# Recurrent attention, convolutions and feed-forward layer, then a Fourier-mixing layer

A Trainium2 kernel in Tile, and a series of changes to it. Each change is traced through the code, then its result is given.

`layer0` runs generators (`project`, `scan`, `attend_and_convolve`, `convolve_time`, `open_feed`, `feed_forward`) over 64 chunks of 128 channels by 512 time steps, and `in_turn` interleaves the stages of two batches. Matmuls accumulate in PSUM tiles two banks wide or one, VectorE and ScalarE move the results to SBUF, and intermediate activations pass through DRAM tiles such as `x2d`, `tod` and `x4`. `layer1` then transforms along time with DFT matrices, mixes the modes and inverts, adding the moving average. Tile derives the waits from each tile's accesses and hands out slots per tag, while `tc.manual_schedule` keeps TensorE in the written order. `prepare` folds the layer-norm vectors once into `cgr`, `fix` and `tb_all`, using short-lived scratch tiles.

## The inputs

The reference program's inputs, by name, type and shape:

~~~text
x: float32 [4, 512, 128, 64]
L0_conv_ln_attn_g: float32 [8192]
L0_conv_ln_attn_b: float32 [8192]
L0_conv_ln_freq_g: float32 [8192]
L0_conv_ln_freq_b: float32 [8192]
L0_conv_ln_time_g: float32 [8192]
L0_conv_ln_time_b: float32 [8192]
L0_conv_Wk: float32 [8192, 64]
L0_conv_Wv: float32 [8192, 64]
L0_conv_Wr: float32 [8192, 64]
L0_conv_Wo: float32 [64, 8192]
L0_conv_w_decay: float32 [64]
L0_conv_freq_W: float32 [64, 64, 3]
L0_conv_freq_b: float32 [64]
L0_conv_time_W: float32 [8192, 1, 3]
L0_conv_time_b: float32 [8192]
L0_conv_time_ln_g: float32 [8192]
L0_conv_time_ln_b: float32 [8192]
L0_conv_ffn_W1: float32 [64, 256]
L0_conv_ffn_b1: float32 [256]
L0_conv_ffn_W2: float32 [256, 64]
L0_conv_ffn_b2: float32 [64]
L1_conv_w_real: float32 [64, 128, 128]
L1_conv_w_imag: float32 [64, 128, 128]
~~~

## The kernel

This version passes the check below.

~~~python
from contextlib import ExitStack
import numpy as np
import concourse.bass as bass
import concourse.tile as tile
from concourse import mybir
from concourse.masks import make_identity
from concourse._compat import with_exitstack
F32 = mybir.dt.float32
AF = mybir.ActivationFunctionType
ALU = mybir.AluOpType
PSUM = bass.MemoryType.PSUM
DRAM = bass.MemoryType.DRAM
P = 128
T = 512
NF = 128
H = 64
D = NF * H
NCH = D // P
SL = 512
NS = D // SL
NPR = NCH // 2
NT = T // P
S = 64
FF = 4 * H
M = 128
KMA = 25
HALO = KMA // 2
MODES = np.concatenate([np.arange(0, M, 2), np.arange(1, M, 2)])
EPS = 1e-5
G1, B1, G2, B2, G3, B3, TB, G4, B4, W0, W1, W2 = range(12)
@with_exitstack
def conv_seq_kernel(
    ctx: ExitStack,
    tc: tile.TileContext,
    x: bass.AP,
    xt: bass.AP,
    vecs: bass.AP,
    wkvr: bass.AP,
    wo: bass.AP,
    wdec: bass.AP,
    wconv: bass.AP,
    fbias: bass.AP,
    w1: bass.AP,
    fb1: bass.AP,
    w2: bass.AP,
    fb2: bass.AP,
    wri: bass.AP,
    dft: bass.AP,
    dfte: bass.AP,
    idft: bass.AP,
    avg: bass.AP,
    avgh: bass.AP,
    out: bass.AP,
):
    B = x.shape[0]
    dram = ctx.enter_context(tc.tile_pool(name="dram", bufs=1, space=DRAM))
    x4 = [dram.tile([T, D], F32, tag=f"x4_{b}", name=f"x4_{b}") for b in range(B)]
    layer0(tc, dram, x, xt, vecs, wkvr, wo, wdec, wconv, fbias, w1, fb1, w2, fb2, x4)
    layer1(tc, x4, wri, dft, dfte, idft, avg, avgh, out)
@with_exitstack
def layer0(ctx, tc, dram, x, xt, vecs, wkvr, wo, wdec, wconv, fbias, w1, fb1, w2, fb2, x4):
    nc = tc.nc
    B = x.shape[0]
    x2d = [dram.tile([NCH, P, T], F32, tag=f"x2_{b}", name=f"x2_{b}") for b in range(B)]
    tod = [dram.tile([NCH, P, T], F32, tag=f"to_{b}", name=f"to_{b}") for b in range(B)]
    cgd = dram.tile([NCH, 2, P], F32, tag="cgd", name="cgd")
    const = ctx.enter_context(tc.tile_pool(name="const", bufs=1))
    fr = ctx.enter_context(tc.tile_pool(name="fr", bufs=3))
    bk = ctx.enter_context(tc.tile_pool(name="bk", bufs=2))
    rowp = ctx.enter_context(tc.tile_pool(name="rowp", bufs=1))
    tiny = ctx.enter_context(tc.tile_pool(name="tiny", bufs=2))
    ps_a = ctx.enter_context(tc.tile_pool(name="ps_a", bufs=1, space=PSUM))
    ps_c = ctx.enter_context(tc.tile_pool(name="ps_c", bufs=1, space=PSUM))
    ps_s = ctx.enter_context(tc.tile_pool(name="ps_s", bufs=1, space=PSUM))
    ps_m = ctx.enter_context(tc.tile_pool(name="ps_m", bufs=1, space=PSUM))
    ps_p = ctx.enter_context(tc.tile_pool(name="ps_p", bufs=1, space=PSUM))
    def two(pool, tag):
        return pool.tile([P, 2, SL], F32, tag=tag, name=tag)
    ident = const.tile([P, P], F32, name="ident")
    make_identity(nc, ident)
    mhalf = const.tile([P, NT], F32, name="mhalf")
    nc.gpsimd.memset(mhalf, -0.5)
    ones = const.tile([P, 32], F32, name="ones")
    nc.gpsimd.memset(ones, 1.0)
    pick = const.tile([P, 2], F32, name="pick")
    nc.gpsimd.memset(pick, 0.0)
    for q in range(4):
        nc.gpsimd.memset(pick[32 * q : 32 * q + 1, q % 2 : q % 2 + 1], 1.0 / D)
    onesd = const.tile([P, 1], F32, name="onesd")
    nc.gpsimd.memset(onesd, 1.0 / D)
    def load(name, src):
        t = const.tile(list(src.shape), F32, name=name)
        nc.scalar.dma_start(t, src)
        return t
    vec = load("vec", vecs)
    wc_sb = load("wc_sb", wconv)
    dec = load("dec", wdec)
    fb_sb = load("fb_sb", fbias)
    w1_sb = load("w1_sb", w1)
    fb1_sb = load("fb1_sb", fb1)
    w2_sb = load("w2_sb", w2)
    fb2_sb = load("fb2_sb", fb2)
    sel = const.tile([P, 2, 2, S], F32, name="sel")
    for k in range(2):
        for i in range(2):
            nc.vector.tensor_copy(sel[:, k, i, :], ident[:, k * S : (k + 1) * S])
    nc.scalar.activation(dec, dec, AF.Exp)
    nc.scalar.activation(dec, dec, AF.Exp, scale=-1.0)
    decb = const.tile([P, T], F32, name="decb")
    nc.vector.tensor_copy(decb, dec.to_broadcast([P, T]))
    cgr = const.tile([P, NPR, H], F32, name="cgr")
    at_one = const.tile([P, 2], F32, name="at_one")
    nc.vector.tensor_reduce(at_one[:, 0:1], ident.rearrange("p (q k) -> p q k", k=32)[:, :, 1], mybir.AxisListType.X, ALU.add)
    nc.vector.tensor_scalar(at_one[:, 1:2], at_one[:, 0:1], -1.0, 1.0, ALU.mult, ALU.add)
    tb_all = const.tile([P, NCH], F32, name="tb_all")
    fix = const.tile([P, NCH, 2], F32, name="fix")
    def prepare():
        both = rowp.tile([P, SL], F32, tag="rg", name="both")[:, 0:P].rearrange("p (k c) -> p k c", k=2)
        pc = two(ps_c, "c")
        for k, v in ((0, G2), (1, B2)):
            o = pc[:, k, :]
            nc.tensor.matmul(o[:, 0:NCH], lhsT=wc_sb[:, 0:P], rhs=vec[:, v, :], start=True, stop=True)
            nc.tensor.matmul(
                o[0:H, 1:NCH], lhsT=wc_sb[H:P, P:], rhs=vec[H:P, v, 0 : NCH - 1], start=False, stop=True,
                skip_group_check=True,
            )
            nc.tensor.matmul(
                o[H:P, 0 : NCH - 1], lhsT=wc_sb[0:H, P:], rhs=vec[0:H, v, 1:NCH], start=False, stop=True,
                skip_group_check=True,
            )
        nc.vector.tensor_scalar_mul(both[:, 0, :], pc[:, 0, 0:NCH], -1.0)
        nc.vector.tensor_scalar(both[:, 1, :], pc[:, 1, 0:NCH], fb_sb, None, ALU.add)
        pg = two(ps_c, "c")
        nc.tensor.transpose(pg[:, 0, 0:P], both.rearrange("p k c -> p (k c)"), ident)
        cgt = rowp.tile([P, SL], F32, tag="state", name="cgt")[:, 0:P]
        nc.vector.tensor_copy(cgt, pg[:, 0, 0:P])
        for k in range(2):
            nc.scalar.dma_start(cgd[:, k, :], cgt[k * NCH : (k + 1) * NCH, :])
        cg4 = cgd.rearrange("(i j) k (h m) -> h j k i m", j=2, h=2)
        for h in range(2):
            for j in range(2):
                q = 32 * (2 * h + j)
                nc.scalar.dma_start(cgr[q : q + 2, :, :], cg4[h, j])
        t01 = rowp.tile([P, SL], F32, tag="rg", name="t01")[:, 0:P].rearrange("p (k c) -> p k c", k=2)
        t0, t1 = t01[:, 0, :], t01[:, 1, :]
        nc.vector.tensor_tensor(t0, vec[:, W0, :], vec[:, B3, :], ALU.mult)
        nc.vector.tensor_tensor(t1, vec[:, W1, :], vec[:, B3, :], ALU.mult)
        nc.vector.tensor_tensor(t1, t1, t0, ALU.add)
        nc.vector.tensor_scalar_mul(fix[:, :, 0], t1, -1.0)
        nc.vector.tensor_scalar_mul(fix[:, :, 1], t0, -1.0)
        nc.vector.tensor_tensor(tb_all, vec[:, W2, :], vec[:, B3, :], ALU.mult)
        nc.vector.tensor_tensor(tb_all, tb_all, t1, ALU.add)
        nc.vector.tensor_tensor(tb_all, tb_all, vec[:, TB, :], ALU.add)
        for k in (W0, W1, W2):
            nc.vector.tensor_tensor(vec[:, k, :], vec[:, k, :], vec[:, G3, :], ALU.mult)
    sums = {}
    def rsqrt(rs, var):
        nc.gpsimd.tensor_scalar(rs, var, EPS, None, ALU.add)
        nc.gpsimd.tensor_tensor(rs, rs, mhalf, ALU.pow)
    def cols(name):
        return tiny.tile([P, NT], F32, tag=name, name=name)
    def spread(ps, col):
        for t in range(NT):
            nc.tensor.matmul(
                ps[:, t * P : (t + 1) * P], lhsT=col[:, t : t + 1].to_broadcast([P, P]), rhs=ident,
                start=True, stop=True,
            )
    def add_up(st, i, pair, squares, first, last):
        for j in range(2):
            for k, src in ((0, pair), (1, squares)):
                q = 2 * j + k
                nc.tensor.matmul(
                    st[32 * q : 32 * q + 32, :], lhsT=ones, rhs=src[:, j, :],
                    start=first, stop=last,
                )
    def finish(st, bank, tag):
        s_sb = rowp.tile([P, SL], F32, tag="s", name="s_sb")
        nc.scalar.copy(s_sb, st)
        yield CHAIN
        pm = bank()
        for t in range(NT):
            nc.tensor.matmul(
                pm[:, 2 * t : 2 * t + 2], lhsT=s_sb[:, t * P : (t + 1) * P], rhs=pick,
                start=True, stop=True,
            )
        me = tiny.tile([P, NT, 2], F32, tag=f"me{tag}", name="me")
        nc.vector.tensor_copy(me.rearrange("p t k -> p (t k)"), pm[:, 0 : 2 * NT])
        return me[:, :, 0], me[:, :, 1]
    def moments(mean, square, tag):
        var, rs, mrs = cols(f"var{tag}"), cols(f"rs{tag}"), cols(f"mrs{tag}")
        nc.vector.tensor_tensor(var, mean, mean, ALU.mult)
        nc.vector.tensor_tensor(var, square, var, ALU.subtract)
        rsqrt(rs, var)
        nc.vector.tensor_tensor(mrs, mean, rs, ALU.mult)
        return rs, mrs
    def rows(bank, a, b, names):
        both = rowp.tile([P, 2, SL], F32, tag=names, name=names)
        for k, col in enumerate((a, b)):
            pb = bank()
            spread(pb, col)
            nc.scalar.copy(both[:, k, :], pb)
            yield CHAIN
        return both[:, 0, :], both[:, 1, :]
    def pair_of(row):
        return row.unsqueeze(1).to_broadcast([P, 2, SL])
    def load_x(b, i):
        xp = fr.tile([P, 2, SL], F32, tag="xp", name="xp")
        nc.sync.dma_start(xp, xt[b, 2 * i : 2 * i + 2].rearrange("c p t -> p c t"))
        return xp
    def c_bank():
        return two(ps_c, "c")
    def of_a():
        return two(ps_a, "a")[:, 0, :]
    def of_p():
        return ps_p.tile([P, SL], F32, tag="p", name="p")
    projected = {}
    scanned = {}
    carried = {}
    causal = {}
    scale = {}
    opened = {}
    begin = {}
    free_s = [True]
    held = [False]
    def project(b):
        pa = two(ps_m, "m") if b == 1 else two(ps_a, "a")
        held[0] = b == 1
        if b == 0:
            psum_w = two(ps_m, "m")
            psum_q = ps_p.tile([P, SL], F32, tag="p", name="psum_q")
            st = ps_s.tile([P, SL], F32, tag="s", name="st")
        else:
            stt = rowp.tile([P, NT, NS, 6], F32, tag="stt", name="stt")
        waiting = None
        for i in range(NPR):
            first, last = i == 0, i == NPR - 1
            if b == 0:
                wq = two(fr, "x1")[:, :, 0 : 4 * S + 1]
            else:
                both = fr.tile([P, 2, 4 * S + SL], F32, tag="wx", name="both", bufs=2)
                wq, xk = both[:, :, 0 : 4 * S], both[:, :, 4 * S :]
            nc.sync.dma_start(wq[:, :, 0 : 4 * S], wkvr[2 * i : 2 * i + 2].rearrange("c p s -> p c s"))
            xp = load_x(b, i)
            if b == 0:
                nc.gpsimd.memset(wq[:, :, 4 * S :], 1.0)
                for j in range(2):
                    c = 2 * i + j
                    at = dict(start=c == 0, stop=c == NCH - 1)
                    w = wq[:, j, :]
                    nc.tensor.matmul(psum_w[:, 0, 0:2], lhsT=w[:, 0:P], rhs=vec[:, G1 : B1 + 1, c], **at)
                    nc.tensor.matmul(psum_w[0:S, 1, 0:2], lhsT=w[:, P : P + S], rhs=vec[:, G1 : B1 + 1, c], **at)
                    nc.tensor.matmul(psum_q[S:P, 0 : S + 1], lhsT=w[:, P + S : P + 2 * S], rhs=w[:, P + S :], **at)
                sq1 = bk.tile([P, 2, SL], F32, tag="sq", name="sq1")
                nc.scalar.activation(sq1, xp, AF.Square)
                if waiting is not None:
                    add_up(st, *waiting, i == 1, False)
                waiting = i, xp, sq1
            else:
                s, h = i // 2, i % 2 * 2
                nc.sync.dma_start(
                    xk, x[b, h * P : (h + 2) * P, s * SL : (s + 1) * SL].rearrange("(t p) d -> p t d", p=P)
                )
                for t in range(2):
                    nc.vector.bn_stats(stt[:, h + t, s, :], xk[:, t, :])
            for j in range(2):
                w = wq[:, j, 0 : 3 * S]
                nc.vector.tensor_scalar_mul(w, w, vec[:, G1, 2 * i + j : 2 * i + j + 1])
            for j in range(2):
                for k in range(2):
                    nc.tensor.matmul(
                        pa[:, k, :], lhsT=wq[:, j, k * P : (k + 1) * P], rhs=xp[:, j, :],
                        start=first and j == 0, stop=last and j == 1,
                    )
                yield 1.0
        if b == 0:
            add_up(st, *waiting, False, True)
        kvrg = rowp.tile([P, 2, SL], F32, tag="kvrg", name="kvrg")
        nc.scalar.copy(kvrg, pa)
        held[0] = False
        if b == 0:
            projected[b] = kvrg, st, psum_w, psum_q
        else:
            projected[b] = kvrg, stt
    def scan(b):
        kvrg, *left = projected.pop(b)
        bank = of_p if b == 1 else of_a
        rs, sq = cols("rs1"), cols("sq1")
        mean = cols("mean1")
        var = cols("var1")
        if b == 0:
            st, psum_w, psum_q = left
            m1, s1 = yield from finish(st, bank, 1)
            nc.vector.tensor_copy(mean, m1)
            nc.vector.tensor_copy(sq, s1)
            nc.vector.tensor_tensor(var, mean, mean, ALU.mult)
            nc.vector.tensor_tensor(var, sq, var, ALU.subtract)
        else:
            stt, = left
            mv = tiny.tile([P, NT, 2], F32, tag="mv", name="mv")
            for t in range(NT):
                nc.vector.bn_aggr(mv[:, t, :], stt[:, t, :, :])
            nc.vector.tensor_copy(mean, mv[:, :, 0])
            nc.vector.tensor_tensor(sq, mean, mean, ALU.mult)
            nc.vector.tensor_tensor(sq, sq, mv[:, :, 1], ALU.add)
            nc.vector.tensor_copy(var, mv[:, :, 1])
        rsqrt(rs, var)
        if b == 0:
            w_sb = const.tile([P, 2, 2], F32, name="w_sb")
            nc.vector.tensor_copy(w_sb[:, 0, :], psum_w[:, 0, 0:2])
            nc.vector.tensor_copy(w_sb[0:S, 1, :], psum_w[0:S, 1, 0:2])
            pw = bank()
            for q, (k, n) in enumerate(((0, P), (1, P), (0, S))):
                nc.tensor.matmul(
                    pw[:, 2 * q : 2 * q + 2], lhsT=sel[0:n, k, :, :].rearrange("p i s -> p (i s)"),
                    rhs=w_sb[0:n, q // 2, :], start=True, stop=True,
                )
            gw = sums["gw"] = const.tile([P, 3], F32, name="gw")
            bw = sums["bw"] = const.tile([P, 3], F32, name="bw")
            pw3 = pw[:, 0:6].rearrange("p (q k) -> p q k", k=2)
            nc.vector.tensor_scalar_mul(gw, pw3[:, :, 0], -1.0)
            nc.vector.tensor_copy(bw, pw3[:, :, 1])
            qo = sums["qo"] = const.tile([P, S + 1], F32, name="qo")
            nc.vector.tensor_copy(qo[S:P, 0:S], psum_q[S:P, 0:S])
            nc.vector.tensor_scalar_mul(qo[S:P, S:], psum_q[S:P, S : S + 1], 1.0 / D)
        gw, bw, qo = sums["gw"], sums["bw"], sums["qo"]
        rb, mb = yield from rows(bank, rs, mean, "rm3")
        if b == 0:
            kv = two(fr, "x1")
        else:
            kv = fr.tile([P, 2, 4 * S + SL], F32, tag="wx", name="kv", bufs=2)[:, :, 0:SL]
        for k in range(2):
            pk = bank()
            nc.tensor.matmul(
                pk, lhsT=sel[:, k, :, :].rearrange("p i s -> p (i s)"), rhs=kvrg[:, 0, :],
                start=True, stop=True,
            )
            nc.vector.scalar_tensor_tensor(kv[:, k, :], mb, gw[:, k : k + 1], pk, ALU.mult, ALU.add)
            nc.vector.tensor_tensor(kv[:, k, :], kv[:, k, :], rb, ALU.mult)
            yield CHAIN
        pr = bank()
        nc.tensor.matmul(
            pr, lhsT=sel[0:S, 0, :, :].rearrange("p i s -> p (i s)"), rhs=kvrg[0:S, 1, :],
            start=True, stop=True,
        )
        rg = rowp.tile([P, SL], F32, tag="rg", name="rg")
        nc.vector.scalar_tensor_tensor(rg, mb, gw[:, 2:3], pr, ALU.mult, ALU.add)
        nc.vector.tensor_tensor(rg, rg, rb, ALU.mult)
        nc.scalar.activation(rg, rg, AF.Sigmoid, bias=bw[:, 2:3])
        nc.vector.tensor_scalar(kv[:, 1, :], kv[:, 1, :], bw[:, 1:2], None, ALU.add)
        nc.vector.scalar_tensor_tensor(kv[:, 0, :], kv[:, 0, :], bw[:, 0:1], kv[:, 1, :], ALU.add, ALU.mult)
        state = rowp.tile([P, SL], F32, tag="state", name="state")
        nc.vector.tensor_tensor_scan(state, decb, kv[:, 0, :], 0.0, ALU.mult, ALU.add)
        rst = rowp.tile([P, SL], F32, tag="rst", name="rst", bufs=2)
        nc.vector.tensor_tensor(rst, rg, state, ALU.mult)
        yield CHAIN
        pq = bank()
        nc.tensor.matmul(pq[S:P, :], lhsT=qo[S:P, 0:S], rhs=rst[S:P, :], start=True, stop=True)
        hs = rowp.tile([P, SL], F32, tag="rg", name="hs")
        nc.vector.scalar_tensor_tensor(hs[S:P, :], kvrg[S:P, 1, :], 2.0, pq[S:P, :], ALU.mult, ALU.add)
        nc.vector.tensor_tensor(hs[S:P, :], hs[S:P, :], rst[S:P, :], ALU.mult)
        yield CHAIN
        pe = bank()
        for t in range(NT):
            tt = slice(t * P, (t + 1) * P)
            nc.tensor.matmul(pe[:, t : t + 1], lhsT=rst[S:P, tt], rhs=qo[S:P, S:], start=True, stop=True)
            nc.tensor.matmul(pe[:, NT + t : NT + t + 1], lhsT=hs[S:P, tt], rhs=onesd[S:P, :], start=True, stop=True)
        mean2 = cols("mean2")
        nc.vector.tensor_tensor(mean2, pe[:, 0:NT], mean, ALU.add)
        nc.vector.tensor_tensor(sq, pe[:, NT : 2 * NT], sq, ALU.add)
        rs, mrs = moments(mean2, sq, 2)
        scanned[b] = rst, rs, mrs
        yield CHAIN
    def attend_and_convolve(b):
        rst, rs, mrs = scanned.pop(b)
        rb, mb = yield from rows(of_a, rs, mrs, "rm")
        nc.vector.tensor_scalar(mb, mb, at_one[:, 1:2], at_one[:, 0:1], ALU.mult, ALU.add)
        st = ps_s.tile([P, SL], F32, tag="s", name="st")
        free_s[0] = False
        x1s, zs, ws, waiting = {}, {}, {}, {}
        def attend(i):
            xp = load_x(b, i)
            wo_sb = fr.tile([P, P], F32, tag="wo", name="wo_sb")
            nc.sync.dma_start(wo_sb, wo[:, i, :])
            at = two(ps_a, "a")
            for j in range(2):
                js = slice(j * S, (j + 1) * S)
                nc.tensor.matmul(at[:, j, :], lhsT=wo_sb[js, :], rhs=rst[js, :], start=True, stop=True)
            x1 = x1s[i] = fr.tile([P, 2, SL], F32, tag="x1", name="x1")
            nc.vector.tensor_tensor(x1, at, xp, ALU.add)
            z = fr.tile([P, 2, SL], F32, tag="z", name="z", bufs=4)
            for j in range(2):
                zs[2 * i + j] = z[:, j, :]
            nc.vector.tensor_tensor(z, x1, pair_of(rb), ALU.mult)
        def scaled(i):
            wcs = fr.tile([P, 2, P + H], F32, tag="wcs", name="wcs")
            for j in range(2):
                c = 2 * i + j
                ws[c] = wcs[:, j, :]
                nc.scalar.mul(wcs[:, j, :], wc_sb, vec[:, G2, c : c + 1])
        def convolve(i):
            cv = c_bank() if i % 2 or held[0] else two(ps_m, "m")
            for h in range(2):
                for j in range(2):
                    q = 32 * (2 * h + j)
                    nc.tensor.matmul(
                        cv[h * H : (h + 1) * H, j, :], lhsT=cgr[q : q + 2, i, :], rhs=mb[q : q + 2, :],
                        start=True, stop=False,
                    )
            for j in range(2):
                c = 2 * i + j
                if c > 0:
                    nc.tensor.matmul(cv[0:H, j, :], lhsT=ws[c - 1][H:P, P:], rhs=zs[c - 1][H:P, :], start=False,
                                     stop=False)
                if c < NCH - 1:
                    nc.tensor.matmul(cv[H:P, j, :], lhsT=ws[c + 1][0:H, P:], rhs=zs[c + 1][0:H, :], start=False,
                                     stop=False)
            for j in range(2):
                c = 2 * i + j
                nc.tensor.matmul(cv[:, j, :], lhsT=ws[c][:, 0:P], rhs=zs[c], start=False, stop=True)
            nc.scalar.activation(cv, cv, AF.Gelu_apprx_tanh)
            x2 = two(bk, "x2")
            nc.vector.tensor_tensor(x2, cv, x1s.pop(i), ALU.add)
            nc.gpsimd.dma_start(x2d[b][2 * i : 2 * i + 2].rearrange("c p t -> p c t"), x2)
            sq2 = bk.tile([P, 2, SL], F32, tag="sq", name="sq2")
            nc.scalar.activation(sq2, x2, AF.Square)
            for c in (2 * i - 2, 2 * i - 1):
                zs.pop(c, None)
                ws.pop(c, None)
            if i + 2 < NPR:
                scaled(i + 2)
            waiting[i] = x2, sq2
        for i in range(2):
            scaled(i)
        for i in range(NPR + 3):
            if i < NPR:
                attend(i)
                yield 1.0
            if 1 < i < NPR + 2:
                convolve(i - 2)
                yield 5.0
            if i > 2:
                add_up(st, i - 3, *waiting.pop(i - 3), i == 3, i == NPR + 2)
                yield 1.0
        begin[attend_and_convolve], free_s[0] = b + 1, True
        mean3, sq3 = yield from finish(st, of_a, 3)
        carried[b] = moments(mean3, sq3, 3)
    def spare(tag, n):
        return fr.tile([P, 2, n], F32, tag=tag, name=tag, bufs={"z": 4, "wx": 2}.get(tag, 3))
    def fetch(tag, src, b, i):
        t = bk.tile([P, 2, SL + 2], F32, tag=tag, name=tag, bufs=3 if tag == "kx" else 2)[:, :, 0:SL]
        nc.sync.dma_start(t, src[b][2 * i : 2 * i + 2].rearrange("c p t -> p c t"))
        return t
    def convolve_time(b):
        bank = of_a if b == B - 1 else of_p
        rb, mb = yield from rows(bank, *carried.pop(b), "rm" if b == B - 1 else "rm3")
        st = bank()
        waiting = {}
        for i in range(NPR + 2):
            if i > 1:
                add_up(st, i - 2, *waiting.pop(i - 2), i == 2, i == NPR + 1)
            if i < NPR:
                if b == B - 1:
                    x2, xr, to = spare("xp", SL), spare("x1", SL), spare("z", SL)
                    xh = spare("wx", 4 * S + SL)[:, :, 0 : SL + 2]
                    sq = two(bk, "sq")
                    nc.sync.dma_start(x2, x2d[b][2 * i : 2 * i + 2].rearrange("c p t -> p c t"))
                else:
                    x2, xr, to = fetch("kx", x2d, b, i), two(bk, "kd"), bk.tile([P, 2, SL], F32, tag="k3", name="to", bufs=3)
                    xh = bk.tile([P, 2, SL + 2], F32, tag="kh", name="xh")
                    sq = bk.tile([P, 2, SL], F32, tag="sq4", name="sq4", bufs=2)
                nc.vector.tensor_tensor(xr, x2, pair_of(rb), ALU.mult)
                nc.gpsimd.memset(xh[:, :, 0:2], 0.0)
                nc.vector.tensor_tensor(xh[:, :, 2:], xr, pair_of(mb), ALU.subtract)
                for j in range(2):
                    c = slice(2 * i + j, 2 * i + j + 1)
                    nc.scalar.activation(
                        to[:, j, :], xh[:, j, 2:], AF.Identity, bias=tb_all[:, c], scale=vec[:, W2, c]
                    )
                    for k, w in ((1, W1), (0, W0)):
                        nc.vector.scalar_tensor_tensor(
                            to[:, j, :], xh[:, j, k : SL + k], vec[:, w, c], to[:, j, :], ALU.mult, ALU.add
                        )
                cc = slice(2 * i, 2 * i + 2)
                nc.gpsimd.tensor_tensor(to[:, :, 0:2], to[:, :, 0:2], fix[:, cc, :], ALU.add)
                nc.gpsimd.dma_start(tod[b][cc].rearrange("c p t -> p c t"), to)
                nc.scalar.activation(sq, to, AF.Square)
                waiting[i] = to, sq
            yield 7.0
        mean, sq = yield from finish(st, bank, 4)
        causal[b] = moments(mean, sq, 4)
    def residual(b, i):
        rb, mb = scale[b]
        x2 = fetch("kx", x2d, b, i)
        to = fetch("kh", tod, b, i)
        d = two(bk, "kd")
        nc.vector.tensor_tensor(d, to, pair_of(rb), ALU.mult)
        nc.vector.tensor_tensor(d, d, pair_of(mb), ALU.subtract)
        x3 = spare("z", SL) if b == B - 1 and i == 0 else bk.tile([P, 2, SL], F32, tag="k3", name="x3", bufs=3)
        for j in range(2):
            c = slice(2 * i + j, 2 * i + j + 1)
            nc.scalar.activation(d[:, j, :], d[:, j, :], AF.Identity, bias=vec[:, B4, c], scale=vec[:, G4, c])
        nc.vector.tensor_tensor(x3, d, x2, ALU.add)
        return x3
    def open_feed(b):
        last = b == B - 1
        scale[b] = yield from rows(of_a if last else of_p, *causal.pop(b), "rm3" if last else "rm4")
        opened[b] = residual(b, 0)
        yield CHAIN
    def feed_forward(b):
        x3s = {0: opened.pop(b)}
        mids, x4s, obs = {}, {}, {}
        def widen(c, m):
            x3 = x3s[c // 2][:, c % 2, :]
            pm = c_bank() if m else two(ps_m, "m")
            for h in range(2):
                hs = slice(h * H, (h + 1) * H)
                nc.tensor.matmul(
                    pm[:, h, :], lhsT=w1_sb[hs, m * P : (m + 1) * P], rhs=x3[hs, :], start=True, stop=True
                )
            mid = mids[c, m] = bk.tile([P, 2, SL], F32, tag="mid", name="mid", bufs=4)
            nc.scalar.activation(mid, pm, AF.Gelu_apprx_tanh, bias=fb1_sb[:, m : m + 1])
        def narrow(c):
            pa = ps_p.tile([P, SL], F32, tag="p", name="pa")
            for m in range(2):
                mid = mids.pop((c, m))
                for h in range(2):
                    nc.tensor.matmul(
                        pa[h * H : (h + 1) * H, :], lhsT=w2_sb[:, m, :], rhs=mid[:, h, :],
                        start=(m == 0), stop=(m == 1),
                    )
            x4t = x4s[c] = bk.tile([P, SL], F32, tag="x4t", name="x4t", bufs=3)
            nc.vector.scalar_tensor_tensor(x4t, pa, fb2_sb, x3s[c // 2][:, c % 2, :], ALU.add, ALU.add)
            if c % 2:
                x3s.pop(c // 2)
        def store(c):
            x4t = x4s.pop(c)
            pool, tag = (ps_s, "s") if free_s[0] else (ps_p, "p")
            pt = pool.tile([P, NT, P], F32, tag=tag, name="pt")
            for t in range(NT):
                nc.tensor.transpose(pt[:, t, :], x4t[:, t * P : (t + 1) * P], ident)
            s = c // 4
            if c % 4 == 0:
                obs[s] = bk.tile([P, NT, SL], F32, tag="ob", name="ob")
            nc.scalar.copy(obs[s][:, :, c % 4 * P : (c % 4 + 1) * P], pt)
            if c % 4 == 3:
                nc.gpsimd.dma_start(
                    x4[b][:, s * SL : (s + 1) * SL].rearrange("(t p) d -> p t d", p=P), obs.pop(s)
                )
        for c in range(NCH + 2):
            if c < NCH:
                widen(c, 0)
                widen(c, 1)
            if c % 2 == 0 and c // 2 + 1 < NPR:
                x3s[c // 2 + 1] = residual(b, c // 2 + 1)
            yield 2.0
            if 0 < c <= NCH:
                narrow(c - 1)
            if c > 1:
                store(c - 2)
            yield 2.5
    CHAIN = 6.0
    def run(b, stages):
        for stage, share in stages:
            for weight in stage(b):
                yield weight * share / whole[stage]
    def in_turn(leads, *pairs):
        at, running = [0.0, 0.0], [None, None]
        def step(k):
            n = int(at[k])
            b, *stages = pairs[n][k]
            if running[k] is None:
                first = stages[0][0]
                if first in needed and b not in needed[first] or begin.get(first, b) < b:
                    return False
                running[k] = run(b, stages)
            share = next(running[k], None)
            if share is None:
                running[k] = None
                at[k] = n + 1.0
            else:
                at[k] = min(at[k] + share, n + 0.999)
            return True
        while min(at) < len(pairs):
            n = int(at[0])
            lead = leads[n] + (leads[n + 1] - leads[n]) * (at[0] - n) if n < len(pairs) else 0.0
            k = 1 if at[1] < at[0] + lead else 0
            if at[k] >= len(pairs) or not step(k):
                step(1 - k)
    def nothing(b):
        yield 1.0
    J, Z, A, C, O, F = project, scan, attend_and_convolve, convolve_time, open_feed, feed_forward
    begin[A] = 0
    needed = {A: scanned, C: carried, O: causal, F: opened}
    whole = {
        J: 2.0 * NPR, Z: 7 * CHAIN, A: 7.0 * NPR + 3 * CHAIN, C: 7.0 * (NPR + 2) + 3 * CHAIN, O: 3 * CHAIN,
        F: 4.5 * (NCH + 2), nothing: 1.0,
    }
    with tc.manual_schedule(engines={nc.tensor.engine}):
        for _ in project(0):
            pass
        prepare()
        in_turn(
            (0.12, 0.12, 0.08, 0.04, 0.08, 0.02, -0.05, 0.08, 0.0),
            ((0, (Z, 0.12), (A, 0.88)), (1, (J, 0.88), (Z, 0.12))),
            ((0, (C, 1.0)), (1, (A, 1.0))),
            ((0, (O, 0.05), (F, 0.95)), (2, (J, 0.88), (Z, 0.12))),
            ((1, (C, 1.0)), (2, (A, 1.0))),
            ((1, (O, 0.05), (F, 0.95)), (3, (J, 0.88), (Z, 0.12))),
            ((2, (C, 1.0)), (3, (A, 1.0))),
            ((2, (O, 0.05), (F, 0.95)), (3, (C, 0.95), (O, 0.05))),
            ((3, (F, 1.0)), (3, (nothing, 1.0))),
        )
@with_exitstack
def layer1(ctx, tc, x4, wri, dft, dfte, idft, avg, avgh, out):
    nc = tc.nc
    B = len(x4)
    CG = 4
    G = 2
    const = ctx.enter_context(tc.tile_pool(name="const1", bufs=1))
    spec = ctx.enter_context(tc.tile_pool(name="spec", bufs=1))
    io = ctx.enter_context(tc.tile_pool(name="io", bufs=2))
    ps = ctx.enter_context(tc.tile_pool(name="ps", bufs=4, space=PSUM))
    def load(name, src):
        t = const.tile(list(src.shape), F32, name=name)
        nc.scalar.dma_start(t, src)
        return t
    dft_sb = load("dft_sb", dft)
    dfte_sb = load("dfte_sb", dfte)
    idft_sb = load("idft_sb", idft)
    avg_sb = load("avg_sb", avg)
    avgh_sb = load("avgh_sb", avgh)
    def bank(tag):
        return ps.tile([P, SL], F32, tag=tag, name=tag)
    def by_c(row):
        return row.rearrange("p (a c l) -> p a l c", c=H, l=2)
    def by_n(row):
        return row.rearrange("p (a l c) -> p a l c", c=H, l=2)
    def evacuate(i, dst, src):
        if i % 2:
            nc.scalar.copy(dst, src)
        else:
            nc.vector.tensor_copy(dst, src)
    def slab(b, s):
        xin = io.tile([P, NT, SL], F32, tag="xin", name="xin", bufs=3)
        nc.sync.dma_start(
            xin, x4[b][:, s * SL : (s + 1) * SL].rearrange("(c p) d -> p c d", p=P)
        )
        return xin
    def transform(b, xf):
        for s in range(NS):
            c = slice(s * SL, (s + 1) * SL)
            xin = slab(b, s)
            edge = io.tile([H, SL], F32, tag="edge", name="edge")
            for r in range(2):
                nc.gpsimd.dma_start(edge[32 * r : 32 * r + HALO, :], x4[b][0:HALO, c])
                nc.gpsimd.dma_start(edge[32 * r + HALO : 32 * r + 2 * HALO, :], x4[b][T - HALO : T, c])
            uv = []
            for op in (ALU.add, ALU.subtract):
                t = io.tile([P, 2, SL], F32, tag=f"uv{len(uv)}", name="uv")
                nc.vector.tensor_tensor(t, xin[:, 0:2, :], xin[:, 2:4, :], op)
                uv.append(t)
            pf = [bank("a"), bank("a")]
            for r in range(2):
                at = slice(32 * r, 32 * r + 2 * HALO)
                for h in range(2):
                    hs = slice(h * H, (h + 1) * H)
                    nc.tensor.matmul(pf[r][hs, :], lhsT=dfte_sb[at, hs], rhs=edge[at, :], start=True, stop=False)
            for r in range(2):
                for i in range(2):
                    for h in range(2):
                        nc.tensor.matmul(
                            pf[r][h * H : (h + 1) * H, :], lhsT=dft_sb[:, h, i, r, :], rhs=uv[h][:, i, :],
                            start=False, stop=(i == 1),
                        )
            for r in range(2):
                nc.scalar.copy(by_c(xf[:, r, c]), by_n(pf[r]))
    def mix(xf):
        xc = xf.rearrange("p b r (a c l) -> p b r a c l", c=H, l=2)
        for g in range(H // CG):
            w = io.tile([P, CG, 3, M], F32, tag="w", name="w")
            nc.sync.dma_start(w[:, :, 0:2, :], wri[:, g * CG : (g + 1) * CG, :, :])
            nc.gpsimd.tensor_scalar(w[:, :, 2, :], w[:, :, 1, :], -1.0, 0.0, ALU.mult, ALU.add)
            for q in range(CG // 2):
                c0 = g * CG + 2 * q
                py = [bank("b"), bank("b")]
                for r in range(2):
                    for j in range(2):
                        o = py[r][:, j * G * NF : (j + 1) * G * NF]
                        nc.tensor.matmul(
                            o, lhsT=w[:, 2 * q + j, r, :], rhs=xc[:, :, 0, :, c0 + j, :], start=True,
                            stop=False,
                        )
                        nc.tensor.matmul(
                            o, lhsT=w[:, 2 * q + j, 2 if r == 0 else 0, :], rhs=xc[:, :, 1, :, c0 + j, :],
                            start=False, stop=True,
                        )
                for r in range(2):
                    for b in range(G):
                        evacuate(
                            b,
                            xc[:, b, r, :, c0 : c0 + 2, :],
                            py[r].rearrange("p (c b a l) -> p b a c l", c=2, b=G, l=2)[:, b],
                        )
    def invert(b, xf):
        halves = {}
        def waves(s):
            c = slice(s * SL, (s + 1) * SL)
            out = []
            for i in range(2):
                eo = [bank("a"), bank("a")]
                for r in range(2):
                    for h in range(2):
                        hs = slice(h * H, (h + 1) * H)
                        nc.tensor.matmul(
                            eo[h], lhsT=idft_sb[hs, r, i, :], rhs=xf[hs, r, c],
                            start=(r == 0), stop=(r == 1),
                        )
                even = io.tile([P, SL], F32, tag="even", name="even")
                nc.scalar.copy(even, eo[0])
                pm = io.tile([P, 2, SL], F32, tag=f"uv{i}", name="pm")
                for k, op in enumerate((ALU.add, ALU.subtract)):
                    nc.vector.tensor_tensor(pm[:, k, :], even, eo[1], op)
                out.append(pm)
            halves[s] = out
        def trends(s):
            c = slice(s * SL, (s + 1) * SL)
            xin = slab(b, s)
            halo = io.tile([P, SL], F32, tag="halo", name="halo")
            for j in range(NT):
                at = 32 * j
                if j > 0:
                    nc.sync.dma_start(halo[at : at + HALO, :], x4[b][j * P - HALO : j * P, c])
                    at += HALO
                if j + 1 < NT:
                    nc.sync.dma_start(halo[at : at + HALO, :], x4[b][(j + 1) * P : (j + 1) * P + HALO, c])
            po = [bank("b") for _ in range(NT)]
            for j in range(NT):
                nc.tensor.matmul(po[j], lhsT=avg_sb[:, j, :], rhs=xin[:, j, :], start=True, stop=False)
            for j in range(NT):
                at = slice(32 * j, 32 * j + (HALO if j in (0, NT - 1) else 2 * HALO))
                nc.tensor.matmul(po[j], lhsT=avgh_sb[at, :], rhs=halo[at, :], start=False, stop=True)
            pm = halves.pop(s)
            for j in range(NT):
                nc.vector.tensor_tensor(by_n(xin[:, j, :]), by_n(po[j]), by_c(pm[j % 2][:, j // 2, :]), ALU.add)
            nc.scalar.dma_start(out[b, :, c].rearrange("(c p) d -> p c d", p=P), xin)
        for s in range(NS + 1):
            if s < NS:
                waves(s)
            if s > 0:
                trends(s - 1)
    with tc.manual_schedule(engines={nc.tensor.engine}):
        for b0 in range(0, B, G):
            xf = spec.tile([P, G, 2, D], F32, tag="xf", name="xf")
            for b in range(G):
                transform(b0 + b, xf[:, b, :, :])
            mix(xf)
            for b in range(G):
                invert(b0 + b, xf[:, b, :, :])
def _constants():
    a = np.zeros((T, T))
    for t in range(T):
        for s in range(t - HALO, t + KMA - HALO):
            a[t, min(max(s, 0), T - 1)] += 1.0 / KMA
    around = np.zeros((T, T))
    for t in range(T):
        for s in range(t - HALO, t + KMA - HALO):
            around[t, s % T] += 1.0 / KMA
    k, n = MODES, np.arange(T)
    angle = 2.0 * np.pi * ((k[:, None] * n[None, :]) % T) / T
    waves = np.stack([np.cos(angle), -np.sin(angle)])
    dft = waves @ (np.eye(T) - around)
    dft = np.stack([dft[:, :H, : T // 2], dft[:, H:, : T // 2]])
    at = np.concatenate([np.arange(HALO), np.arange(T - HALO, T)])
    edge = (waves @ (around - a))[:, :, at]
    dfte = np.zeros((2, 32, M))
    dfte[:, : 2 * HALO] = edge.transpose(0, 2, 1)
    weight = np.where(k == 0, 1.0, 2.0)[:, None] / T
    idft = waves * weight
    idft[1, k == 0] = 0.0
    tiles = [slice(i * P, (i + 1) * P) for i in range(NT)]
    avg = np.stack([a[s, s].T for s in tiles], axis=1)
    avgh = np.zeros((NT, 32, P))
    for j, s in enumerate(tiles):
        at = [t for t in range(s.start - HALO, s.start) if t >= 0]
        at += [t for t in range(s.stop, s.stop + HALO) if t < T]
        avgh[j, : len(at)] = a[s][:, at].T
    c = {
        "dft": dft.transpose(3, 0, 1, 2).reshape(2, P, 2, 2, H).transpose(1, 2, 0, 3, 4),
        "dfte": dfte.reshape(2 * 32, M),
        "idft": idft[:, :, : T // 2].reshape(2, M, 2, P).transpose(1, 0, 2, 3),
        "avg": avg,
        "avgh": avgh.reshape(P, P),
    }
    return {n: v.astype(np.float32) for n, v in c.items()}
def _inputs(x, i):
    def cols(v):
        return v.reshape(NCH, P).T
    time_w = i["time_W"].reshape(D, 3)
    vecs = [i[n] for n in ("ln_attn_g", "ln_attn_b", "ln_freq_g", "ln_freq_b", "ln_time_g")]
    vecs += [i[n] for n in ("ln_time_b", "time_b", "time_ln_g", "time_ln_b")]
    vecs += [time_w[:, k] for k in range(3)]
    wkvr = np.concatenate([i["Wk"], i["Wv"], i["Wr"], i["Wo"].T], axis=1)
    wo = i["Wo"].reshape(S, NPR, 2, P).transpose(2, 0, 1, 3)
    taps = i["freq_W"].transpose(2, 1, 0)
    wconv = np.zeros((P, 3 * H), np.float32)
    for a in range(2):
        for b in range(2):
            wconv[a * H : (a + 1) * H, b * H : (b + 1) * H] = taps[a - b + 1]
    wconv[H:, 2 * H :] = taps[0]
    wconv[:H, 2 * H :] = taps[2]
    b = x.shape[0]
    a = {
        "x": x.reshape(b, T, D),
        "xt": x.reshape(b, T, D).transpose(0, 2, 1).reshape(b, NCH, P, T),
        "vecs": np.stack([cols(v) for v in vecs], axis=1),
        "wkvr": wkvr.reshape(NCH, P, 4 * S),
        "wo": wo.reshape(P, NPR, P),
        "wdec": np.concatenate([i["w_decay"]] * 2)[:, None],
        "wconv": wconv,
        "fbias": np.concatenate([i["freq_b"]] * 2)[:, None],
        "w1": np.concatenate([i["ffn_W1"]] * 2, axis=0),
        "fb1": i["ffn_b1"].reshape(2, P).T,
        "w2": i["ffn_W2"].reshape(2, P, H).transpose(1, 0, 2),
        "fb2": np.concatenate([i["ffn_b2"]] * 2)[:, None],
        "wri": np.stack([i["w_real"], i["w_imag"]], axis=2)[:, MODES][..., MODES].transpose(1, 0, 2, 3),
        **_constants(),
    }
    return {n: np.ascontiguousarray(v) for n, v in a.items()}
def kernel(**inputs):
    import concourse.bacc as _bacc
    from concourse.bass_utils import run_bass_kernel_spmd as _run
    given = {n.split("_conv_", 1)[-1]: np.asarray(v) for n, v in inputs.items()}
    x = given.pop("x")
    arrays = _inputs(x, given)
    nc = _bacc.Bacc("TRN2", target_bir_lowering=False, num_devices=1)
    args = [nc.dram_tensor(f"in_{n}", v.shape, F32, kind="ExternalInput").ap() for n, v in arrays.items()]
    args.append(nc.dram_tensor("out_0", (x.shape[0], T, D), F32, kind="ExternalOutput").ap())
    with tile.TileContext(nc) as tc:
        conv_seq_kernel(tc, *args)
    r = _run(nc, [{f"in_{n}": v for n, v in arrays.items()}], core_ids=[0])
    return r.results[0]["out_0"].reshape(x.shape)
~~~

## The check

Each version is built for the chip and then run in the instruction-level simulator with its race detector on. The run must end, and the outputs must be finite and agree with the reference within bounds. A version can fail by a data race (a PSUM bank conflict among them), a semaphore race, a deadlock, NaN or inf, wrong values, a read of memory that it has not written, or a refusal by the build. The simulator fills memory that was never written with NaN and refuses most reads of bytes that still belong to an earlier tile. Tile gives a tile its slot at its first write; tiles of one tag take their slots in the order in which the code first writes them, while other ready work may be reordered; a deadlock over slots is found when the kernel is built.

## Change 1, to the kernel above

~~~diff
--- before.py
+++ after.py
@@ -141,7 +141,7 @@
             for j in range(2):
                 q = 32 * (2 * h + j)
                 nc.scalar.dma_start(cgr[q : q + 2, :, :], cg4[h, j])
-        t01 = rowp.tile([P, SL], F32, tag="rg", name="t01")[:, 0:P].rearrange("p (k c) -> p k c", k=2)
+        t01 = tiny.tile([P, 2, NCH], F32, tag="t0", name="t01", bufs=1)
         t0, t1 = t01[:, 0, :], t01[:, 1, :]
         nc.vector.tensor_tensor(t0, vec[:, W0, :], vec[:, B3, :], ALU.mult)
         nc.vector.tensor_tensor(t1, vec[:, W1, :], vec[:, B3, :], ALU.mult)
~~~

The scratch tile `t01` in `prepare` moves from a slice of the `rowp` tag `rg` to its own single-slot tag `t0` in `tiny`. Two things are to be checked: whether SBUF has room for the added `t0` slot beside the other pools, and whether `t0` and `t1` keep the shape and write-before-read order on which `fix` and `tb_all` rely.

`t01` is now `[P, 2, NCH]` in F32 with `bufs=1`, which is 2 × 64 × 4 = 512 bytes. `tiny` held 18 tags of 32 bytes in two slots each, 1,152 bytes, and now holds 1,664. By the printed shapes `const`, `fr`, `bk` and `rowp` take 18,688 + 59,392 + 104,608 + 28,160 = 210,848 bytes; `rowp` does not shrink, because `both` and the tiles of `scan` still use `rg`. Of about 208 KiB usable, about 2,000 bytes remain, so `tiny` fits.

`t01[:, 0, :]` and `t01[:, 1, :]` are `[P, 64]`, the shape of `vec[:, W0, :]` and the shape the old slice gave. The first two `tensor_tensor` lines write all of `t0` and all of `t1`; the third adds `t0` into `t1`. Only then do the `fix` lines and `tb_all` read them, and Tile's tracking of the tile turns each read after write into a wait. `prepare` is called once and nothing else uses tag `t0`, so the single slot never changes owner and no reader meets foreign or unwritten bytes.

Verdict: it passes the check.

Result: the version passed the check.

## Change 2, to the kernel above

~~~diff
--- before.py
+++ after.py
@@ -115,7 +115,7 @@
     tb_all = const.tile([P, NCH], F32, name="tb_all")
     fix = const.tile([P, NCH, 2], F32, name="fix")
     def prepare():
-        both = rowp.tile([P, SL], F32, tag="rg", name="both")[:, 0:P].rearrange("p (k c) -> p k c", k=2)
+        both = tiny.tile([P, 2, NCH], F32, tag="t0", name="both", bufs=1)
         pc = two(ps_c, "c")
         for k, v in ((0, G2), (1, B2)):
             o = pc[:, k, :]
~~~

The tile `both` in `prepare` moves from a slice of the `rowp` tag `rg` to a single-slot `tiny` tag `t0`, leaving `t01` on `rg`. Two things are to be checked: whether SBUF has room for the added `t0` slot, and whether `both` still flattens to the 128 contiguous columns, all written, that the transpose into `pg` reads.

`both` becomes `[P, 2, NCH]` in F32, 512 bytes, in one slot. The 18 existing tags of `tiny` take 18 × 2 × 32 = 1,152 bytes, so the pool grows to 1,664. The four SBUF pools opened before it sum to 18,688 + 59,392 + 104,608 + 28,160 = 210,848 bytes, and `rg` stays in `rowp` for `t01` and for `scan`. About 212,992 bytes are usable, which leaves 2,144, enough for 1,664.

In the new tile `k` steps by 64 elements and `c` has 64 of them, so `both.rearrange("p k c -> p (k c)")` is one contiguous run of 128 columns on 128 partitions. `tensor_scalar_mul` fills `both[:, 0, :]` and `tensor_scalar` fills `both[:, 1, :]`. Their sources `pc[:, k, 0:NCH]` are written on all 128 partitions by the first matmul of each `k`. The transpose reads the tile after those two writes, and Tile makes TensorE wait for VectorE. `t01` now takes `rg` first, with no earlier owner to wait for, and `scan` takes that slot after the last reader of `t01`.

Verdict: it passes the check.

Result: the version passed the check.

## Change 3, on top of change 1

~~~diff
--- before.py
+++ after.py
@@ -108,14 +108,16 @@
     nc.scalar.activation(dec, dec, AF.Exp, scale=-1.0)
     decb = const.tile([P, T], F32, name="decb")
     nc.vector.tensor_copy(decb, dec.to_broadcast([P, T]))
-    cgr = const.tile([P, NPR, H], F32, name="cgr")
+    ends = [const.tile([P, 8, H], F32, name=f"ends{k}") for k in range(2)]
+    for t in ends:
+        nc.gpsimd.memset(t, 0.0)
     at_one = const.tile([P, 2], F32, name="at_one")
-    nc.vector.tensor_reduce(at_one[:, 0:1], ident.rearrange("p (q k) -> p q k", k=32)[:, :, 1], mybir.AxisListType.X, ALU.add)
+    nc.vector.tensor_tensor(at_one[:, 0:1], ident[:, 1:2], ident[:, H + 1 : H + 2], ALU.add)
     nc.vector.tensor_scalar(at_one[:, 1:2], at_one[:, 0:1], -1.0, 1.0, ALU.mult, ALU.add)
     tb_all = const.tile([P, NCH], F32, name="tb_all")
     fix = const.tile([P, NCH, 2], F32, name="fix")
     def prepare():
-        both = rowp.tile([P, SL], F32, tag="rg", name="both")[:, 0:P].rearrange("p (k c) -> p k c", k=2)
+        both = tiny.tile([P, 2, NCH], F32, tag="t0", name="both", bufs=1)
         pc = two(ps_c, "c")
         for k, v in ((0, G2), (1, B2)):
             o = pc[:, k, :]
@@ -132,15 +134,10 @@
         nc.vector.tensor_scalar(both[:, 1, :], pc[:, 1, 0:NCH], fb_sb, None, ALU.add)
         pg = two(ps_c, "c")
         nc.tensor.transpose(pg[:, 0, 0:P], both.rearrange("p k c -> p (k c)"), ident)
-        cgt = rowp.tile([P, SL], F32, tag="state", name="cgt")[:, 0:P]
+        cgt = tiny.tile([P, P], F32, tag="cgt", name="cgt", bufs=1)
         nc.vector.tensor_copy(cgt, pg[:, 0, 0:P])
         for k in range(2):
             nc.scalar.dma_start(cgd[:, k, :], cgt[k * NCH : (k + 1) * NCH, :])
-        cg4 = cgd.rearrange("(i j) k (h m) -> h j k i m", j=2, h=2)
-        for h in range(2):
-            for j in range(2):
-                q = 32 * (2 * h + j)
-                nc.scalar.dma_start(cgr[q : q + 2, :, :], cg4[h, j])
         t01 = tiny.tile([P, 2, NCH], F32, tag="t0", name="t01", bufs=1)
         t0, t1 = t01[:, 0, :], t01[:, 1, :]
         nc.vector.tensor_tensor(t0, vec[:, W0, :], vec[:, B3, :], ALU.mult)
@@ -381,39 +378,45 @@
             xp = load_x(b, i)
             wo_sb = fr.tile([P, P], F32, tag="wo", name="wo_sb")
             nc.sync.dma_start(wo_sb, wo[:, i, :])
+            if i % 4 == 0:
+                for h in range(2):
+                    nc.sync.dma_start(
+                        ends[i // 4 % 2][h * H : h * H + 2, :, :],
+                        cgd[2 * i : 2 * i + 8, :, h * H : (h + 1) * H].rearrange("c k h -> k c h"),
+                    )
             at = two(ps_a, "a")
             for j in range(2):
                 js = slice(j * S, (j + 1) * S)
                 nc.tensor.matmul(at[:, j, :], lhsT=wo_sb[js, :], rhs=rst[js, :], start=True, stop=True)
+            wcs = fr.tile([P, 2, P + H], F32, tag="wcs", name="wcs", bufs=4)
+            for j in range(2):
+                c = 2 * i + j
+                ws[c] = wcs[:, j, :]
+                nc.scalar.mul(wcs[:, j, :], wc_sb, vec[:, G2, c : c + 1])
             x1 = x1s[i] = fr.tile([P, 2, SL], F32, tag="x1", name="x1")
             nc.vector.tensor_tensor(x1, at, xp, ALU.add)
             z = fr.tile([P, 2, SL], F32, tag="z", name="z", bufs=4)
             for j in range(2):
                 zs[2 * i + j] = z[:, j, :]
             nc.vector.tensor_tensor(z, x1, pair_of(rb), ALU.mult)
-        def scaled(i):
-            wcs = fr.tile([P, 2, P + H], F32, tag="wcs", name="wcs")
-            for j in range(2):
-                c = 2 * i + j
-                ws[c] = wcs[:, j, :]
-                nc.scalar.mul(wcs[:, j, :], wc_sb, vec[:, G2, c : c + 1])
         def convolve(i):
             cv = c_bank() if i % 2 or held[0] else two(ps_m, "m")
-            for h in range(2):
-                for j in range(2):
-                    q = 32 * (2 * h + j)
+            for j in range(2):
+                c, o = 2 * i + j, 2 * i + 1 - j
+                if c > 0:
                     nc.tensor.matmul(
-                        cv[h * H : (h + 1) * H, j, :], lhsT=cgr[q : q + 2, i, :], rhs=mb[q : q + 2, :],
-                        start=True, stop=False,
+                        cv[0:H, j, :], lhsT=ws[c - 1][H:P, P:], rhs=zs[c - 1][H:P, :], start=j == 0, stop=False
                     )
-            for j in range(2):
-                c = 2 * i + j
-                if c > 0:
-                    nc.tensor.matmul(cv[0:H, j, :], lhsT=ws[c - 1][H:P, P:], rhs=zs[c - 1][H:P, :], start=False,
-                                     stop=False)
                 if c < NCH - 1:
-                    nc.tensor.matmul(cv[H:P, j, :], lhsT=ws[c + 1][0:H, P:], rhs=zs[c + 1][0:H, :], start=False,
-                                     stop=False)
+                    nc.tensor.matmul(
+                        cv[H:P, j, :], lhsT=ws[c + 1][0:H, P:], rhs=zs[c + 1][0:H, :], start=j == 0, stop=False
+                    )
+                for h in range(2):
+                    hs = slice(h * H, (h + 1) * H)
+                    nc.tensor.matmul(
+                        cv[hs, 1 - j, :], lhsT=ends[i // 4 % 2][hs, o % 8, :], rhs=mb[hs, :],
+                        start=j == 0 or (o == 0 and h == 0), stop=False,
+                    )
             for j in range(2):
                 c = 2 * i + j
                 nc.tensor.matmul(cv[:, j, :], lhsT=ws[c][:, 0:P], rhs=zs[c], start=False, stop=True)
@@ -426,11 +429,7 @@
             for c in (2 * i - 2, 2 * i - 1):
                 zs.pop(c, None)
                 ws.pop(c, None)
-            if i + 2 < NPR:
-                scaled(i + 2)
             waiting[i] = x2, sq2
-        for i in range(2):
-            scaled(i)
         for i in range(NPR + 3):
             if i < NPR:
                 attend(i)
~~~

The resident `cgr` gives way to two zeroed `ends` buffers refilled from `cgd`, `convolve` reorders its matmuls, `wcs` moves into `attend`, and `prepare` scratch moves to `tiny`. Two things are to be checked: whether the first matmul into each half of each `cv` bank alone carries `start=True`, and whether `ends[i // 4 % 2]` holds the right chunks, zero elsewhere, at every read.

At `i == 0`, pass `j == 0` opens `cv[H:P, 0, :]` with the neighbour matmul and both halves of `cv[:, 1, :]` with the `ends` matmuls. Pass `j == 1` sets `start` only for `o == 0 and h == 0`, which opens `cv[0:H, 0, :]`. For larger `i`, every half opens in pass `j == 0`. Each half is opened once, by its first matmul.

Chunk `o` is `2 * i` or `2 * i + 1`, inside the eight loaded at `i % 4 == 0`, so `o % 8` is the right column; rows beyond the two loaded in each half keep the memset zeros. The contents hold.

At `i == 0` the `ends` matmul into `cv[0:H, 1, :]` reads operand partitions 0 to 63. Two matmuls later `ws[c - 1][H:P, P:]` feeds that same half from partitions 64 to 127. Both are 64×64 tiles, and only PE's written order separates them. The Trainium skill's page "TensorE: Matmul & The Clock Gate" has such row tiles start about 4 ns apart and overlap. Its page "PSUM — Partial Sum Buffer" makes two different row tiles of one tiling mode writing one bank quadrant a collision. `cv[H:P, 0, :]` has the same fault later in the pass.

Verdict: it fails with a data race.

Result: the version failed with a data race.

~~~text
PsumBankConflict: PSUM bank conflict (core 0): PE WRITE(c_1230) and the earlier PE WRITE(c_1230) both use PSUM bank 3, partitions 0-31, and nothing orders them: the earlier instruction is PE instruction #544 and engine PE is only synchronized with PE instructions through #540. PSUM collision: two Tensor Engine matmuls from different row tiles (stationary operands at SBUF partitions 0 and 64, tiling mode 64x64) write the same PSUM bank quadrant (partitions 0-63 and 0-63) without ordering. The PE array runs different row tiles of one tiling mode concurrently; on trn2 this is NRT error 1004 (PSUM_COLLISION) at 4 or more fp32 columns per matmul and silently wrong sums at 1-2 columns. Order the two with a semaphore wait, or put them on different banks. (neuron-cc's scheduler fences such pairs, in a pass concourse does not run; Tile serializes the accesses to each PSUM bank.)
[cut]
~~~

## Change 4, to the kernel above

~~~diff
--- before.py
+++ after.py
@@ -132,7 +132,7 @@
         nc.vector.tensor_scalar(both[:, 1, :], pc[:, 1, 0:NCH], fb_sb, None, ALU.add)
         pg = two(ps_c, "c")
         nc.tensor.transpose(pg[:, 0, 0:P], both.rearrange("p k c -> p (k c)"), ident)
-        cgt = rowp.tile([P, SL], F32, tag="state", name="cgt")[:, 0:P]
+        cgt = tiny.tile([P, P], F32, tag="cgt", name="cgt", bufs=1)
         nc.vector.tensor_copy(cgt, pg[:, 0, 0:P])
         for k in range(2):
             nc.scalar.dma_start(cgd[:, k, :], cgt[k * NCH : (k + 1) * NCH, :])
~~~

The tile `cgt` in `prepare` moves from a slice of the `rowp` tag `state` to its own single-slot tag `cgt` in `tiny`. Two things are to be checked: whether SBUF has room for the added `cgt` slot beside the other pools, and whether the copy from `pg`, the stores to `cgd` and the loads into `cgr` stay ordered without the `state` slot.

`cgt` is now `[P, P]` in F32, 128 × 4 = 512 bytes, where the old slice sat in a 2,048-byte `state` slot. That slot stays, because `scan` still allocates `state`, so `rowp` keeps its 28,160 bytes. With `const` at 18,688, `fr` at 59,392 and `bk` at 104,608, 210,848 bytes are taken of the roughly 212,992 usable, and 2,144 remain. `tiny` has 18 two-slot tags of 32 bytes, 1,152 bytes; `cgt` brings it to 1,664, which fits.

`tensor_copy` on VectorE writes all 128 × 128 elements of `cgt` from `pg[:, 0, 0:P]`. The two stores read rows 0 to 63 for `k == 0` and rows 64 to 127 for `k == 1`, and Tile makes them wait for the copy. The four loads into `cgr` read `cgd` through `cg4`, each taking both values of `k`. `cgd` is itself a pool tile, so Tile tracks its accesses and the loads wait for the completion of both stores, without relying on queue order. `prepare` runs once and no other tile has tag `cgt`, so the slot is never handed on while a store reads it.

Verdict: it passes the check.

Result: the version passed the check.
